# A change to a kernel

A Trainium2 kernel in Tile for eight cores. Each change is traced through the code before it is run; then its result is given, and at the end why.

## The reference

~~~python
import numpy as np
import jax
import jax.numpy as jnp
def _softmax(x, axis=-1):
    return jax.nn.softmax(x, axis=axis)
def _gelu(x):
    return jax.nn.gelu(x, approximate=True)
def _silu(x):
    return jax.nn.silu(x)
def _sigmoid(x):
    return jax.nn.sigmoid(x)
def _layernorm(x, axis=-1, eps=1e-05):
    m = jnp.mean(x, axis=axis, keepdims=True)
    v = jnp.var(x, axis=axis, keepdims=True)
    return (x - m) / jnp.sqrt(v + eps)
def _scatter_add(tgt, idx, src, axis=0):
    return tgt.at[idx].add(src)
def _segment_sum(src, seg, n):
    return jax.ops.segment_sum(src, seg, n)
kernel_name = 'mk_prb_d1_jaxref_r4_805a1b'
def setup_float32(seed: int=0):
    np.random.seed(seed)
    _w = jnp.asarray
    def _L0_attn_setup():
        import jax, jax.numpy as jnp
        import numpy as np
        E, H, W = (256, 16, 64)
        D = E // H
        def _rmsnorm(t, w):
            eps = jnp.finfo(t.dtype).eps
            return t * jax.lax.rsqrt(jnp.mean(t * t, axis=-1, keepdims=True) + eps) * w
        key = jax.random.key(0)
        ks = jax.random.split(key, 11)
        B, T = (2, 512)
        s = 1.0 / np.sqrt(E)
        return {'x': jax.random.normal(ks[0], (B, T, E), jnp.float32), 'wq': jax.random.normal(ks[1], (E, E), jnp.float32) * s, 'bq': jnp.zeros((E,), jnp.float32), 'wk': jax.random.normal(ks[2], (E, E), jnp.float32) * s, 'bk': jnp.zeros((E,), jnp.float32), 'wv': jax.random.normal(ks[3], (E, E), jnp.float32) * s, 'bv': jnp.zeros((E,), jnp.float32), 'wo': jax.random.normal(ks[4], (E, E), jnp.float32) * s, 'bo': jnp.zeros((E,), jnp.float32), 'qn_w': jnp.ones((D,), jnp.float32), 'kn_w': jnp.ones((D,), jnp.float32)}
    _L0_attn_in = _L0_attn_setup()
    def _L0_ffn_setup():
        import jax, jax.numpy as jnp
        import numpy as np
        B, T, D, FF, E, TOP_K = (8, 512, 256, 1024, 8, 2)
        key = jax.random.key(0)
        kx, kr, k1, k2 = jax.random.split(key, 4)
        x = jax.random.normal(kx, (B, T, D), dtype=jnp.float32)
        Wr = jax.random.normal(kr, (E, D), dtype=jnp.float32) * 0.02
        W1 = jax.random.normal(k1, (E, D, FF), dtype=jnp.float32) * 0.02
        W2 = jax.random.normal(k2, (E, FF, D), dtype=jnp.float32) * 0.02
        return {'x': x, 'Wr': Wr, 'W1': W1, 'W2': W2}
    _L0_ffn_in = _L0_ffn_setup()
    _d = {'L0_attn_x': _L0_attn_in['x'], 'L0_attn_wq': _L0_attn_in['wq'], 'L0_attn_bq': _L0_attn_in['bq'], 'L0_attn_wk': _L0_attn_in['wk'], 'L0_attn_bk': _L0_attn_in['bk'], 'L0_attn_wv': _L0_attn_in['wv'], 'L0_attn_bv': _L0_attn_in['bv'], 'L0_attn_wo': _L0_attn_in['wo'], 'L0_attn_bo': _L0_attn_in['bo'], 'L0_attn_qn_w': _L0_attn_in['qn_w'], 'L0_attn_kn_w': _L0_attn_in['kn_w'], 'L0_ffn_Wr': _L0_ffn_in['Wr'], 'L0_ffn_W1': _L0_ffn_in['W1'], 'L0_ffn_W2': _L0_ffn_in['W2']}
    _x0 = _d['L0_attn_x']
    _d['L0_attn_x'] = jax.random.normal(jax.random.fold_in(jax.random.key(0), 1), (8, 1024, 256), dtype=_x0.dtype)
    del _x0
    return _d
def reference_float32(L0_attn_x, L0_attn_wq, L0_attn_bq, L0_attn_wk, L0_attn_bk, L0_attn_wv, L0_attn_bv, L0_attn_wo, L0_attn_bo, L0_attn_qn_w, L0_attn_kn_w, L0_ffn_Wr, L0_ffn_W1, L0_ffn_W2):
    def _L0_attn_ref(x, wq, bq, wk, bk, wv, bv, wo, bo, qn_w, kn_w):
        import jax, jax.numpy as jnp
        import numpy as np
        E, H, W = (256, 16, 64)
        D = E // H
        def _rmsnorm(t, w):
            eps = jnp.finfo(t.dtype).eps
            return t * jax.lax.rsqrt(jnp.mean(t * t, axis=-1, keepdims=True) + eps) * w
        B, T, _ = x.shape
        q = (x @ wq + bq).reshape(B, T, H, D).transpose(0, 2, 1, 3)
        k = (x @ wk + bk).reshape(B, T, H, D).transpose(0, 2, 1, 3)
        v = (x @ wv + bv).reshape(B, T, H, D).transpose(0, 2, 1, 3)
        q = _rmsnorm(q, qn_w)
        k = _rmsnorm(k, kn_w)
        scores = jnp.einsum('bhqd,bhkd->bhqk', q, k) / jnp.sqrt(jnp.float32(D))
        row = jnp.arange(T)[:, None]
        col = jnp.arange(T)[None, :]
        invalid = (col > row) | (row - col >= W)
        neg_inf = jnp.float32(-jnp.inf)
        scores = jnp.where(invalid, neg_inf, scores)
        masked_attn = jnp.where(invalid, 0.0, jax.nn.softmax(scores, axis=-1))
        gene_means = jnp.mean(jax.nn.sigmoid(masked_attn), axis=-1)
        denom = gene_means + 0.5
        sum_inv = jnp.sum(1.0 / denom, axis=2, keepdims=True)
        fitness = 1.0 / (denom * sum_inv)
        scores = scores + jnp.log(fitness)[..., None]
        attn = jax.nn.softmax(scores, axis=-1)
        out = jnp.einsum('bhqk,bhkd->bhqd', attn, v)
        out = out.transpose(0, 2, 1, 3).reshape(B, T, E)
        return out @ wo + bo
    def _L0_ffn_ref(x, Wr, W1, W2):
        import jax, jax.numpy as jnp
        import numpy as np
        B, T, D, FF, E, TOP_K = (8, 512, 256, 1024, 8, 2)
        Bs, Ts, Ds = x.shape
        Ne = Wr.shape[0]
        xf = x.reshape(-1, Ds)
        N = xf.shape[0]
        logits = xf @ Wr.T
        topk_vals, topk_idx = jax.lax.top_k(logits, TOP_K)
        w = jax.nn.softmax(topk_vals.astype(jnp.float32), axis=-1).astype(x.dtype)
        idx_flat = topk_idx.reshape(-1)
        w_flat = w.reshape(-1)
        sort_idx = jnp.argsort(idx_flat)
        rev = sort_idx // TOP_K
        sw = w_flat[sort_idx]
        perm = xf[rev]
        S = perm.shape[0]
        chunks = perm.reshape(Ne, S // Ne, Ds)
        h = jax.nn.gelu(jnp.einsum('ecd,edf->ecf', chunks, W1), approximate=False)
        eo = jnp.einsum('ecf,efd->ecd', h, W2).reshape(S, Ds)
        out = jnp.zeros((N, Ds), dtype=x.dtype).at[rev].add(eo * sw[:, None])
        return out.reshape(Bs, Ts, Ds)
    x = L0_attn_x
    xn = _layernorm(x, axis=-1)
    x = x + _L0_attn_ref(xn, L0_attn_wq, L0_attn_bq, L0_attn_wk, L0_attn_bk, L0_attn_wv, L0_attn_bv, L0_attn_wo, L0_attn_bo, L0_attn_qn_w, L0_attn_kn_w) + _L0_ffn_ref(xn, L0_ffn_Wr, L0_ffn_W1, L0_ffn_W2)
    return x
_drawn_inputs = setup_float32
def setup_float32(seed=0):
    import zlib
    import numpy as np
    out = dict(_drawn_inputs(seed))
    spreads = {'L0_attn_bq': (0.0, 0.479),
     'L0_attn_bk': (0.0, 0.8),
     'L0_attn_bv': (0.0, 0.1),
     'L0_attn_bo': (0.0, 0.1),
     'L0_attn_qn_w': (1.0, 0.6),
     'L0_attn_kn_w': (1.0, 0.2)}
    factors = {}
    for name, (base, spread) in spreads.items():
        noise = np.random.default_rng([zlib.crc32(name.encode()), seed]).standard_normal(out[name].shape)
        drawn = base * np.exp(spread * noise) if base else spread * noise
        out[name] = jnp.asarray(drawn.astype(out[name].dtype))
    for name, factor in factors.items():
        out[name] = (out[name] * factor).astype(out[name].dtype)
    return out
def setup_inputs():
    return {k: jnp.asarray(v).astype(jnp.bfloat16) for k, v in setup_float32(0).items()}
def reference(**inputs):
    out = reference_float32(**{k: v.astype(jnp.float32) for k, v in inputs.items()})
    return jax.tree.map(lambda v: v.astype(jnp.bfloat16), out)
~~~

## The kernel

This version passes the check below. Parts that the changes do not touch are left out, as marked.

~~~python
import numpy as np
from contextlib import ExitStack
from concourse import mybir, bass
from concourse.libnrt import PhysicalAddress, get_dma_mask_from_physical, logical_to_physical_core_id
BF = mybir.dt.bfloat16
F32 = mybir.dt.float32
I32 = mybir.dt.int32
U32 = mybir.dt.uint32
ACT = mybir.ActivationFunctionType
OP = mybir.AluOpType
AX = mybir.AxisListType
NT = (5, 3)
T0 = (0, 5)
ROWS = (1280, 768)
CAP = (384, 256)
GRID = (512, 256)
SAFE = 60.0
def input_shard_spec():
    return {"L0_attn_x": (("core_a", "core_b", "hbm"), None, None)}
def _consts():
    import ml_dtypes
    p = np.arange(128)
    ident = np.eye(128)
    upper = (p[:, None] < p[None, :]).astype(float)
# ... lines 25 to 34 stand in the diff
    lA = np.tile(inval[:, 0:32].T, (4, 1))
    lB = np.tile(inval[:, 32:64].T, (4, 1))
    rsel = np.tile(np.eye(32), (4, 8))
    cb = np.concatenate([ident, upper, ones, blkA, blkT, lA, lB, rsel], 1).astype(ml_dtypes.bfloat16)
# ... lines 39 to 47 stand in the diff
    return np.concatenate([cb[:, 0:128], cfb, cb[:, 128:]], 1), cf.shape[1], np.ascontiguousarray(rk)
def kernel(tc, ins, outs):
    nc = tc.nc
    V, A, P, T, SP = nc.vector, nc.scalar, nc.gpsimd, nc.tensor, nc.sync
    with ExitStack() as es:
        es.enter_context(tc.manual_schedule(engines={mybir.EngineType.PE, mybir.EngineType.Activation, mybir.EngineType.DVE, mybir.EngineType.SP}))
        _body(tc, ins, outs, es, nc, V, A, P, T, SP)
def _body(tc, ins, outs, es, nc, V, A, P, T, SP):
    x = ins["L0_attn_x"]
    out = outs[0]
    W1 = ins["L0_ffn_W1"]
    W2 = ins["L0_ffn_W2"]
    G = [list(range(8))]
    cbn, ncf, rkn = _consts()
    cbd = nc.inline_tensor(cbn, name="cbd")
    rkd = nc.inline_tensor(rkn, name="rkd")
    cp = es.enter_context(tc.sbuf_pool(name="c", bufs=1))
    at_es = ExitStack()
# ... lines 66 to 79 stand in the diff
    xs = cp.tile([128, 8, 256], BF, name="xs")
    xv = x[0].rearrange("(t p) d -> p t d", p=128)
    c1 = 128 + 2 * ncf
    SP.dma_start(out=xs[:, 0:4, :], in_=xv[:, 0:4, :])
    A.dma_start(out=cb[:, 0:c1], in_=cbd[:, 0:c1])
    SP.dma_start(out=xs[:, 4:8, :], in_=xv[:, 4:8, :])
    wr = cp.tile([8, 256], BF, name="wr")
    A.dma_start(out=wr[:], in_=ins["L0_ffn_Wr"][:, :])
    SP.dma_start(out=cb[:, c1:], in_=cbd[:, c1:])
    wq = cp.tile([128, 4, 2, 256], BF, name="wq")
    vec = cp.tile([6, 128], BF, name="vec")
    qk_n = cp.tile([1, 32], BF, name="qk_n")
    bo = cp.tile([1, 256], BF, name="bo")
    rk = cp.tile([128, 8], F32, name="rk")
    for i, nm in enumerate(("wq", "wk", "wv", "wo")):
        SP.dma_start(out=wq[:, i], in_=ins["L0_attn_" + nm].rearrange("(k p) f -> p k f", p=128))
    for i, nm in enumerate(("bq", "bk", "bv")):
        A.dma_start(out=vec[2 * i:2 * i + 2, :], in_=ins["L0_attn_" + nm].rearrange("(g p) -> g p", p=128))
    SP.dma_start(out=qk_n[:, 0:16], in_=ins["L0_attn_qn_w"].rearrange("(o f) -> o f", o=1))
    SP.dma_start(out=qk_n[:, 16:32], in_=ins["L0_attn_kn_w"].rearrange("(o f) -> o f", o=1))
    SP.dma_start(out=bo[:], in_=ins["L0_attn_bo"].rearrange("(o f) -> o f", o=1))
    pid = SP.partition_id()
    SP.dma_start(out=rk[:], in_=rkd[bass.ds(pid, 1), :, :].rearrange("o p r -> p (o r)"))
    w1 = cp.tile([128, 16384], BF, name="w1")
    w2 = cp.tile([128, 16384], BF, name="w2")
    wlist = [(e, k) for e in range(8) for k in range(2)]
    def load_next(gated=True):
        if not wlist:
            return
        e, k = wlist.pop(0)
        dst = (w1, w2)[k][:, e * 2048:(e + 1) * 2048]
        if gated:
            V.memset(dst[0:1, 0:2].bitcast(U32), 0)
# ... lines 113 to 124 stand in the diff
            T.matmul(zb[:], lhsT=zt[:, 0:128], rhs=zt[:], start=True, stop=True)
    xnT = ap.tile([128, 2, 1024], BF, name="xnT", bufs=1)
    kT = ap.tile([128, 2, 1088], BF, name="kT", bufs=1)
    va = ap.tile([128, 8, 16, 17], BF, name="va", bufs=1)
    vs = ap.tile([128, 8, 16, 17], BF, name="vs", bufs=1)
    V.memset(kT[:, :, 0:64], 0.0)
    V.memset(va[:, :, :, 16:17], 1.0)
    V.memset(vs[0:64, 0, :, :], 0.0)
    sg = ap.tile([128, 3, 2, 640], BF, name="sg", bufs=1)
    P.memset(sg[:].rearrange("p t k f -> p (t k f)").bitcast(U32), 0)
    recv = [cp.tile([128, 8, 256], BF, name=f"recv{t}") for t in range(8)]
    for t in range(8):
        P.memset(recv[t][:].rearrange("p r f -> p (r f)").bitcast(U32), 0)
    st = cp.tile([128, 8, 6], F32, name="st")
    mv = cp.tile([128, 8, 2], F32, name="mv")
    xT = ap.tile([128, 2, 1024], BF, name="xT", tag="pe", bufs=2)
    wrT = cp.tile([128, 2, 8], BF, name="wrT")
    rstd = cp.tile([128, 8], F32, name="rstd")
    xn = ap.tile([128, 5, 256], BF, name="xn", bufs=1)
    def xrow(t):
        return xn[:, t, :] if t < 5 else sg[:, t - 5, 0, 0:256]
    def transposes(c, row):
        ps = midb()
        for k in range(2):
            for t in range(4):
                T.transpose(ps[:, k * 512 + t * 128:k * 512 + (t + 1) * 128], row(4 * c + t)[:, k * 128:(k + 1) * 128], ident)
        return ps[:, :].rearrange("p (k f) -> p k f", k=2)
    def stats_pair(t):
        V.bn_stats(out=st[:, t, :], in_=xs[:, t, :])
        V.bn_stats(out=st[:, t + 1, :], in_=xs[:, t + 1, :])
        V.bn_aggr(out=mv[:, t, :], in_=st[:, t, :])
        V.bn_aggr(out=mv[:, t + 1, :], in_=st[:, t + 1, :])
    def root(c):
        A.activation(rstd[:, 4 * c:4 * c + 4], mv[:, 4 * c:4 * c + 4, 1], ACT.Ln, bias=epsl[:, 0:1])
        A.activation(rstd[:, 4 * c:4 * c + 4], rstd[:, 4 * c:4 * c + 4], ACT.Exp, scale=-0.5)
    def normed(t):
        V.tensor_scalar(xrow(t), xs[:, t, :], mv[:, t, 0:1], rstd[:, t:t + 1], OP.subtract, OP.mult)
    pw = midb()
# ... lines 163 to 182 stand in the diff
            T.matmul(pl[:, t * 8:t * 8 + 8], lhsT=xT[:, k, t * 128:(t + 1) * 128], rhs=wrT[:, k, :], start=(k == 0), stop=(k == 1))
    for k in range(2):
        T.matmul(pl[:, 64:72], lhsT=ones, rhs=wrT[:, k, :], start=(k == 0), stop=(k == 1))
    S3 = [128, 8, 8]
    L = cp.tile(S3, F32, name="L")
    tmp = cp.tile(S3, F32, name="tmp")
    oh = [cp.tile(S3, F32, name=f"oh{k}") for k in range(2)]
    lv = cp.tile([128, 2, 8], F32, name="lv")
    rm = cp.tile([128, 8], F32, name="rm")
    M = cp.tile([128, 8, 8], BF, name="M")
    Mp = cp.tile([128, 8, 8], BF, name="Mp")
    Mt = cp.tile([128, 2, 8], BF, name="Mt")
    cnt = cp.tile([128, 2, 8], F32, name="cnt")
    loff = cp.tile([128, 2, 8], F32, name="loff")
    cum = cp.tile([128, 8, 8], F32, name="cum")
    lpos = cp.tile([128, 2, 8], F32, name="lpos")
    sidx = cp.tile([128, 2, 8], I32, name="sidx")
    tmp2 = cp.tile([128, 2, 8, 8], F32, name="tmp2")
    V.memset(Mp[:], 0.0)
    def routing():
        V.tensor_tensor(tmp[:], mv[:, :, 0:1].to_broadcast(S3), pl[:, 64:72].unsqueeze(1).to_broadcast(S3), OP.mult)
        yield
        V.tensor_tensor(L[:], pl[:, 0:64].rearrange("p (t e) -> p t e", e=8), tmp[:], OP.subtract)
        yield
        for k in range(2):
            V.tensor_reduce(lv[:, k, :], L[:], AX.X, OP.max)
            yield
            V.tensor_tensor(tmp[:], L[:], lv[:, k, :].unsqueeze(2).to_broadcast(S3), OP.is_equal)
            yield
            V.tensor_tensor(tmp[:], tmp[:], rev.unsqueeze(1).to_broadcast(S3), OP.mult)
            yield
            V.tensor_reduce(rm[:], tmp[:], AX.X, OP.max)
            yield
            V.tensor_tensor(oh[k][:], rev.unsqueeze(1).to_broadcast(S3), rm[:].unsqueeze(2).to_broadcast(S3), OP.is_equal)
            yield
            if k == 0:
                V.scalar_tensor_tensor(L[:], oh[0][:], -1e30, L[:], OP.mult, OP.add)
                yield
        V.tensor_tensor(M[:], oh[0][:], oh[1][:], OP.add)
        yield
        for j in range(5):
            for h in range(2):
                t = T0[h] + j
                if j < NT[h]:
                    dst = Mp[:, t + 1, :] if j + 1 < NT[h] else Mt[:, h, :]
                    V.tensor_tensor(dst, Mp[:, t, :], M[:, t, :], OP.add)
            yield
        T.matmul(pc[:, 64:80], lhsT=ones, rhs=Mt[:].rearrange("p h e -> p (h e)"), start=True, stop=True)
        T.matmul(pc[:, 0:64], lhsT=upper, rhs=M[:].rearrange("p t e -> p (t e)"), start=True, stop=False)
        T.matmul(pc[:, 0:64], lhsT=ones, rhs=Mp[:].rearrange("p t e -> p (t e)"), start=False, stop=True)
        V.tensor_copy(cnt[:].rearrange("p h e -> p (h e)"), pc[:, 64:80])
        yield
        V.tensor_tensor_scan(loff[:].rearrange("p h e -> p (h e)"), scanm, cnt[:].rearrange("p h e -> p (h e)"), 0.0, OP.mult, OP.add)
        yield
        V.tensor_tensor(loff[:], loff[:], cnt[:], OP.subtract)
        yield
        for h in range(2):
            a, n = T0[h], NT[h]
            V.tensor_tensor(cum[:, a:a + n, :], pc[:, 8 * a:8 * (a + n)].rearrange("p (t e) -> p t e", e=8),
                            loff[:, h, :].unsqueeze(1).to_broadcast([128, n, 8]), OP.add)
        yield
        for k in range(2):
            V.tensor_tensor(tmp2[:, k], oh[k][:], cum[:], OP.mult)
        yield
        V.tensor_reduce(lpos[:], tmp2[:], AX.X, OP.add)
# ... lines 248 to 266 stand in the diff
    vb = cp.tile([128, 4], F32, name="vb")
    bvT = cp.tile([128, 2], BF, name="bvT")
# ... lines 269 to 312 stand in the diff
            c0 = (2 * t2 + u) * 128
            for k in range(2):
                T.matmul(ps[:, u * 256:(u + 1) * 256], lhsT=xnT[:, k, c0:c0 + 128], rhs=wq[:, 2, k, :], start=(k == 0), stop=(k == 1))
        A.copy(va[:, 2 * t2:2 * t2 + 2, :, 0:16].rearrange("p t h d -> p (t h) d"), ps[:].rearrange("p (th d) -> p th d", d=16))
    def v_shift(c):
        lo = max(4 * c, 1)
        SP.dma_start(out=vs[64:128, 4 * c:4 * c + 4, :, :], in_=va[0:64, 4 * c:4 * c + 4, :, :])
        SP.dma_start(out=vs[0:64, lo:4 * c + 4, :, :], in_=va[64:128, lo - 1:4 * c + 3, :, :])
    at = cp.tile([128, 2, 1024], BF, name="at")
    pes, pos, aos = {}, {}, {}
    def scores(t, half):
        rs = (2 * half, 2 * half + 1)
        for u in range(2):
            b = 2 * t + u
            for g in range(2):
                for r in rs:
                    T.matmul(mids[r][:, u * 256 + g * 128:u * 256 + g * 128 + 128], lhsT=kT[32 * r:32 * r + 32, g, 64 * b:64 * b + 128],
                             rhs=qx[32 * r:32 * r + 32, g, :, 64 * b:64 * b + 64], start=(u == 0 and g == 0), stop=False)
        for m in range(2):
            for r in rs:
                T.matmul(mids[r][:].rearrange("p (c q) -> p c q", q=64)[:, :, m * 32:m * 32 + 32], lhsT=lAB[32 * r:32 * r + 32, m * 128:m * 128 + 128],
# ... lines 334 to 341 stand in the diff
        pv = pes[t][:].rearrange("p (r u g e q) -> p r u g e q", r=4, u=2, g=2, e=2)
        for r in (2 * half, 2 * half + 1):
            for g in range(2):
                for e in range(2):
                    hd = g * 8 + 2 * r + e
                    for u in range(2):
                        T.matmul(pos[t][u * 64:u * 64 + 64, hd * 17:hd * 17 + 17], lhsT=pv[:, r, u, g, e, :], rhs=(va if u else vs)[:, t, hd, :], start=True, stop=True)
    def at_norm(t):
        pov = pos[t][:, 0:272].rearrange("p (h d) -> p h d", d=17)
        ri = ap.tile([128, 16], F32, name="ri")
        V.reciprocal(ri[:], pov[:, :, 16])
        yield
        aos[t] = ap.tile([128, 16, 16], BF, name="ao")
# ... lines 355 to 361 stand in the diff
    xres = cp.tile([128, 8, 256], F32, name="xres")
    def wo_tile(t):
        ps = mid()
        for k in range(2):
            T.matmul(ps[:, 0:256], lhsT=at[:, k, t * 128:(t + 1) * 128], rhs=wq[:, 3, k, :], start=(k == 0), stop=(k == 1))
        V.tensor_tensor(xres[:, t, :], ps[:, 0:256], xres[:, t, :], OP.add)
    def gates():
        V.tensor_tensor(wt[:, 1, :], lv[:, 1, :], lv[:, 0, :], OP.subtract)
        yield
        V.tensor_tensor(wt[:, 1, :], wt[:, 1, :], rstd[:], OP.mult)
        yield
        A.activation(wt[:, 1, :], wt[:, 1, :], ACT.Exp)
        V.tensor_scalar(wt[:, 0, :], wt[:, 1, :], 1.0, None, OP.add)
        yield
        V.reciprocal(wt[:, 0, :], wt[:, 0, :])
        yield
        V.tensor_tensor(wt[:, 1, :], wt[:, 1, :], wt[:, 0, :], OP.mult)
        yield
        for t in range(3):
            P.tensor_copy(sg[:, t, 1, 0:256], sg[:, t, 0, 0:256])
            for k in range(2):
                P.tensor_scalar(sg[:, t, k, 256 + 128 * t:384 + 128 * t], ident, wt[:, k, 5 + t:6 + t], None, OP.mult)
    xsd = [dp.tile([1280, 256], BF, name="xsd0"), dp.tile([768, 640], BF, name="xsd1")]
    def scatter(h):
        for t in range(T0[h], T0[h] + NT[h]):
            for k in range(2):
                src = xn[:, t, :] if h == 0 else sg[:, t - 5, k, :]
                i = P.indirect_dma_start(out=xsd[h][:, :], out_offset=bass.IndirectOffsetOnAxis(ap=sidx[:, k, t:t + 1], axis=0), in_=src, in_offset=None)
                tc.declare_no_dep(i.ins, group=f"scat{h}", reason="the rows of two scatters are disjoint")
                tc.add_to_no_dep_group(f"scat{h}", i.ins)
    allc = cp.tile([128, 8, 16], F32, name="allc")
    cre = cp.tile([128, 8, 8], F32, name="cre")
    tot = cp.tile([128, 8], F32, name="tot")
    base = cp.tile([128, 2, 8], F32, name="base")
    eoff = cp.tile([128, 8], F32, name="eoff")
    BT = cp.tile([128, 2, 9, 8], F32, name="BT")
    B = cp.tile([128, 2, 9], F32, name="B")
    w = cp.tile([128, 2, 8], F32, name="w")
    wc = cp.tile([128, 2, 8], F32, name="wc")
    tab = cp.tile([128, 2, 2, 8], I32, name="tab")
    def chunks():
        V.tensor_tensor(cre[:], allc[:, :, 0:8], allc[:, :, 8:16], OP.add)
        yield
        V.tensor_reduce(tot[:], cre[:].rearrange("p r e -> p e r"), AX.X, OP.add)
        V.tensor_tensor(cre[:], cre[:], rk[:].unsqueeze(2).to_broadcast([128, 8, 8]), OP.mult)
        yield
        V.tensor_reduce(base[:, 0, :], cre[:].rearrange("p r e -> p e r"), AX.X, OP.add)
        V.tensor_tensor_scan(eoff[:], scanm[:, 0:8], tot[:], 0.0, OP.mult, OP.add)
        yield
        V.tensor_tensor(eoff[:], eoff[:], tot[:], OP.subtract)
        yield
        V.tensor_tensor(base[:, 0, :], base[:, 0, :], eoff[:], OP.add)
        yield
        V.tensor_tensor(base[:, 1, :], base[:, 0, :], cnt[:, 0, :], OP.add)
        yield
        S9 = [128, 9, 8]
        for h in range(2):
            V.tensor_tensor(BT[:, h], j2048.unsqueeze(2).to_broadcast(S9), base[:, h, :].unsqueeze(1).to_broadcast(S9), OP.subtract)
        yield
        for h in range(2):
            V.scalar_tensor_tensor(BT[:, h], BT[:, h], 0.0, cnt[:, h, :].unsqueeze(1).to_broadcast(S9), OP.max, OP.min)
        yield
        V.tensor_reduce(B[:], BT[:], AX.X, OP.add)
        yield
        V.tensor_tensor(w[:], B[:, :, 1:9], B[:, :, 0:8], OP.subtract)
        V.tensor_copy(tab[:, 0], B[:, :, 0:8])
        yield
        for h in range(2):
            V.tensor_scalar(wc[:, h], w[:, h], 1.0, float(CAP[h]), OP.max, OP.min)
        yield
        V.tensor_copy(tab[:, 1], wc[:])
    def paced(n):
        k = 0
        while True:
            k += 1
            if k % n == 0:
                load_next()
            yield
    def run(*gens):
        gens = list(gens)
        while gens:
            for g_ in list(gens):
                try:
                    next(g_)
                except StopIteration:
                    gens.remove(g_)
    pvv = midb()
# ... lines 449 to 517 stand in the diff
        for c in range(0, n, 4):
            m = min(4, n - c)
            ps = midb()
            for k in range(2):
                for t in range(m):
                    T.transpose(ps[:, k * 512 + t * 128:k * 512 + (t + 1) * 128], xg[h][:, c + t, k * 128:(k + 1) * 128], ident)
            V.tensor_copy(xgT[h][:, :, c * 128:(c + m) * 128], ps[:].rearrange("p (k f) -> p k f", k=2)[:, :, 0:m * 128])
            yield
    er = iter([0])
    se = second()
    for t in range(11):
        if t < 8:
            scores(t, 0)
        if 1 <= t <= 8:
            av(t - 1, 0)
        if t < 8:
            load_next()
        if t < 8:
            scores(t, 1)
        if 1 <= t <= 8:
# ... lines 538 to 547 stand in the diff
            wo_tile(t - 3)
        if t == 6:
            er = expert_rows(0)
        if t == 9:
            for _ in er:
                pass
            er = expert_rows(1)
        if t >= 6:
            next(er, None)
    for _ in se:
        pass
    for _ in er:
        pass
    while wlist:
        load_next()
    ydr = dp.tile([ROWS[0], 256], BF, name="ydr")
    at_es.close()
    wk = es.enter_context(tc.sbuf_pool(name="wk", bufs=2, reuse_waits="tile"))
    pq = es.enter_context(tc.psum_pool(name="pq", bufs=1, reuse_waits="tile"))
    bigs = [pq.tile([128, 1024], F32, name=f"big{i}") for i in range(2)]
    mids = [pq.tile([128, 512], F32, name=f"md{i}") for i in range(4)]
    rng[:] = [0, 4]
    for z in mids:
        T.matmul(z[:], lhsT=zt[:, 0:128], rhs=zt[:], start=True, stop=True)
    yT = [wk.tile([128, 2, ROWS[h] + CAP[h]], BF, name=f"yT{h}", bufs=1) for h in range(2)]
    srT = [T.shape_register(i) for i in range(4)]
    srA = [A.shape_register(i) for i in range(4)]
    slots = [(h, e) for h in range(2) for e in range(8)]
    state = {}
    def slot_pre(i):
        h, e = slots[i]
        cap, grid = CAP[h], GRID[h]
        cs = V.value_load(tab[0:1, 0, h, e:e + 1], min_val=0, max_val=ROWS[h])
        wp = T.value_load(tab[0:1, 1, h, e:e + 1], min_val=1, max_val=cap)
        wa = A.value_load(tab[0:1, 1, h, e:e + 1], min_val=1, max_val=cap)
        sr, sa = srT[i % 4], srA[i % 4]
        T.move_shape([sr], [[(1, wp)]])
        A.move_shape([sa], [[(1, wa), (grid, 1024 // grid)]])
        xc = wk.tile([128, 2, cap], BF, name=f"xc{h}")
        V.tensor_copy(xc[:], xgT[h][:, :, bass.ds(cs, cap)])
        hs = wk.tile([128, 8 * grid], BF, name="hs", tag="hs", padded_shape=[128, 4096])
        state[i] = (hs, cs, sr, sa, xc)
    def slot_w1(i):
        h, e = slots[i]
        cap, grid = CAP[h], GRID[h]
        hs, cs, sr, sa, xc = state[i]
        nb = 1024 // grid
        for f0 in range(0, 8, nb):
            ph = bigs[(f0 // nb) % 2]
            for f in range(nb):
                for k in range(2):
                    o = e * 2048 + k * 1024 + (f0 + f) * 128
                    T.matmul(ph[:, f * grid:f * grid + cap].shape_from_register(sr), lhsT=w1[:, o:o + 128],
                             rhs=xc[:, k, :].shape_from_register(sr), start=(k == 0), stop=(k == 1))
            A.activation(hs[:, f0 * grid:(f0 + nb) * grid].shape_from_register(sa), ph[:].shape_from_register(sa), ACT.Gelu)
            yield
            if nb == 4:
                yield
    def slot_w2(i):
        h, e = slots[i]
        cap, grid = CAP[h], GRID[h]
        hs, cs, sr, sa, xc = state[i]
        for dk in range(2):
            if h == 0 or dk == 0:
                py = mid()
            o_ = 0 if h == 0 else dk * 256
            for f in range(8):
                o = e * 2048 + f * 256 + dk * 128
                T.matmul(py[:, o_:o_ + cap].shape_from_register(sr), lhsT=w2[:, o:o + 128], rhs=hs[:, f * grid:f * grid + cap].shape_from_register(sr), start=(f == 0), stop=(f == 7))
                if f == 3:
                    yield
            if h == 0:
                V.tensor_copy(yT[h][:, dk, bass.ds(cs, cap)], py[:, 0:cap])
            yield
        if h == 1:
            V.tensor_copy(yT[h][:, :, bass.ds(cs, cap)], py[:].rearrange("p (k f) -> p k f", k=2))
    def y_rows(h, c, m, ys):
        ps = midb()
        for t in range(m):
            for dk in range(2):
                T.transpose(ps[:, t * 256 + dk * 128:t * 256 + dk * 128 + 128], yT[h][:, dk, (c + t) * 128:(c + t + 1) * 128], ident)
        A.copy(ys.rearrange("p t d -> p (t d)"), ps[:, 0:m * 256])
# ... lines 630 to 635 left out
    def rank_arm(i):
        for arm in tc.SwitchCoreId([mybir.EngineType.Pool]):
# ... lines 638 to 641 left out
            if r == 0:
# ... lines 643 to 646 left out
                cc.wait_inc(cc.sems[i], n, acquire=[recv[i][:]])
            else:
                cc.remote_dma(recv[i][:, r, :], recv[i][:, 0, :], remote_sem=cc.sems[i], pid=pa.pnc, routing_id=pa.rid, dma_engine_mask=mk)
    def write_out(t):
        SP.dma_start(out=out[:, t * 128:(t + 1) * 128, :].rearrange("r p d -> p r d"), in_=recv[t][:])
    def gather_tile(t):
        yg = []
        for k in range(2):
            y = wk.tile([128, 256], BF, name=f"yg{k}", bufs=5)
            P.indirect_dma_start(out=y[:], out_offset=None, in_=ydr[:, :], in_offset=bass.IndirectOffsetOnAxis(ap=sidx[:, k, t:t + 1], axis=0))
            yg.append(y)
        return yg
    def combine_tile(t, yg):
        acc = wk.tile([128, 256], F32, name="acc")
        V.scalar_tensor_tensor(acc[:], yg[0][:], wt[:, 0, t:t + 1], xres[:, t, :], OP.mult, OP.add)
        V.scalar_tensor_tensor(recv[t][:, 0, :], yg[1][:], wt[:, 1, t:t + 1], acc[:], OP.mult, OP.add)
    slot_pre(0)
    for i in range(17):
        if i < 15:
            slot_pre(i + 1)
        run(*([slot_w1(i)] if i < 16 else []), *([slot_w2(i - 1)] if i > 0 else []))
# ... lines 668 to 674 left out
    ys1 = wk.tile([128, 6, 256], BF, name="ys1", bufs=1)
    y_rows(1, 0, 4, ys1[:, 0:4, :])
    y_rows(1, 4, 2, ys1[:, 4:6, :])
    for t in range(3):
        ps = mid()
        for c in range(6):
            T.matmul(ps[:, 0:256], lhsT=xg[1][:, c, 256 + 128 * t:384 + 128 * t], rhs=ys1[:, c, :], start=(c == 0), stop=(c == 5))
        V.tensor_tensor(recv[5 + t][:, 0, :], ps[:, 0:256], xres[:, 5 + t, :], OP.add)
# ... lines 683 to 685 left out
~~~

## The check

Each version is built for the chip and then run in the instruction-level simulator with its race detector on. The run must end, and the outputs must be finite and agree with the reference within bounds. A version can fail by a data race, a semaphore race, a deadlock, NaN or inf, wrong values, a read of memory that it has not written, or a refusal by the build. The simulator fills memory that was never written with NaN and refuses most reads of bytes that still belong to an earlier tile. Tile gives a tile its slot at its first write; tiles of one tag take their slots in the order in which the code first writes them, while other ready work may be reordered; a deadlock over slots is found when the kernel is built.

## Change 1, to the kernel above

~~~diff
--- before.py
+++ after.py
@@ -25,10 +25,12 @@
     ones = np.ones((128, 128))
     blkA = np.zeros((128, 32))
     blkA[p, p // 16] = 1.0
-    blkT = np.zeros((128, 128))
+    blkT = np.zeros((128, 3, 128))
     for j in range(4):
         for h in range(8):
-            blkT[32 * j + h, 16 * h:16 * h + 16] = 1.0
+            blkT[32 * j + h, 0, 16 * h:16 * h + 16] = 1.0
+            blkT[32 * j + h, 1 + h % 2, 16 * h:16 * h + 16] = 1.0
+    blkT = blkT.reshape(128, 384)
     q = np.arange(64)
     mask = np.where(p[:, None] < 64, p[:, None] > q[None, :], (p[:, None] - 64) <= q[None, :])
     inval = np.where(mask, 0.0, -30000.0)
@@ -39,9 +41,8 @@
     rev = np.tile(8.0 - np.arange(8), (128, 1))
     j2048 = np.tile(2048.0 * np.arange(9), (128, 1))
     scanm = np.tile((np.arange(16) % 8 != 0).astype(float), (128, 1))
-    par = np.stack([(p // 16) % 2 == 0, (p // 16) % 2 == 1], 1).astype(float)
     eps = np.tile(np.array([1e-5, np.finfo(np.float32).eps]), (128, 1))
-    cf = np.concatenate([rev, j2048, scanm, par, eps], 1).astype(np.float32)
+    cf = np.concatenate([rev, j2048, scanm, eps], 1).astype(np.float32)
     cfb = np.ascontiguousarray(cf).view(ml_dtypes.bfloat16)
     rk = (np.arange(8)[None, :] < np.arange(8)[:, None]).astype(np.float32)
     rk = np.repeat(rk[:, None, :], 128, 1)
@@ -66,14 +67,15 @@
     ap = at_es.enter_context(tc.sbuf_pool(name="ap", bufs=2))
     dp = es.enter_context(tc.tile_pool(name="d", bufs=1, space=bass.MemoryType.DRAM))
     pp = at_es.enter_context(tc.psum_pool(name="pp", bufs=1))
-    mids = [pp.tile([128, 512], F32, name=f"mid{i}") for i in range(8)]
+    sc = [pp.tile([128, 1024], F32, name=f"sc{i}") for i in range(2)]
+    mids = [sc[i // 2][:, (i % 2) * 512:(i % 2) * 512 + 512] for i in range(4)] + [pp.tile([128, 512], F32, name=f"mid{i}")[:] for i in range(4, 8)]
     rot = [0]
     rng = [0, 8]
     def mid():
         rot[0] += 1
         return mids[rng[0] + rot[0] % (rng[1] - rng[0])]
     def midb():
-        return mid()[:].bitcast(BF)
+        return mid().bitcast(BF)
     A.preload_act_table_set("natural_log_exp_and_others")
     NCB = cbn.shape[1]
     cb = cp.tile([128, NCB], BF, name="cb")
@@ -113,12 +115,12 @@
         SP.dma_start(out=dst.rearrange("p (k f) -> p k f", k=(2, 8)[k]), in_=(W1, W2)[k][e].rearrange("(k p) f -> p k f", p=128))
     ident = cb[:, 0:128]
     cf = cb[:, 128:c1].bitcast(F32)
-    rev, j2048, scanm, par, epsl = cf[:, 0:8], cf[:, 8:17], cf[:, 17:33], cf[:, 33:35], cf[:, 35:37]
-    upper, ones, blkA, blkT, lAB, rsel = cb[:, c1:c1 + 128], cb[:, c1 + 128:c1 + 256], cb[:, c1 + 256:c1 + 288], cb[:, c1 + 288:c1 + 416], cb[:, c1 + 416:c1 + 672], cb[:, c1 + 672:c1 + 928]
+    rev, j2048, scanm, epsl = cf[:, 0:8], cf[:, 8:17], cf[:, 17:33], cf[:, 33:35]
+    upper, ones, blkA, blkT, lAB, rsel = cb[:, c1:c1 + 128], cb[:, c1 + 128:c1 + 256], cb[:, c1 + 256:c1 + 288], cb[:, c1 + 288:c1 + 672], cb[:, c1 + 672:c1 + 928], cb[:, c1 + 928:c1 + 1184]
     zt = cp.tile([128, 512], BF, name="zt")
     V.memset(zt[:].bitcast(U32), 0)
     for i in range(8):
-        T.matmul(mids[i][:], lhsT=zt[:, 0:128], rhs=zt[:], start=True, stop=True)
+        T.matmul(mids[i], lhsT=zt[:, 0:128], rhs=zt[:], start=True, stop=True)
     def warm(n):
         zb = mid()
         for i in range(n):
@@ -163,20 +165,20 @@
     for k in range(2):
         T.transpose(pw[:, k * 8:k * 8 + 8], wr[:, k * 128:(k + 1) * 128], ident[0:8, 0:8])
     pst = [transposes(c, lambda t: xs[:, t, :]) for c in range(2)]
-    warm(4)
+    warm(2)
     stats_pair(0)
     stats_pair(2)
     root(0)
     A.copy(xT[:, :, 0:512], pst[0])
-    A.copy(xT[:, :, 512:1024], pst[1])
     V.tensor_copy(wrT[:].rearrange("p k e -> p (k e)"), pw[:, 0:16])
     stats_pair(4)
     for t in range(4):
         normed(t)
     pn = transposes(0, xrow)
+    A.copy(xT[:, :, 512:1024], pst[1])
+    V.tensor_copy(xnT[:, :, 0:512], pn)
     stats_pair(6)
     root(1)
-    V.tensor_copy(xnT[:, :, 0:512], pn)
     pl = mid()
     for t in range(8):
         for k in range(2):
@@ -248,19 +250,13 @@
         yield
         V.tensor_copy(sidx[:], lpos[:])
     def side_work():
-        for t in range(4, 8):
-            normed(t)
-            yield
-        pn = transposes(1, xrow)
         V.scalar_tensor_tensor(prod[:], qk_n[:, 0:16].unsqueeze(1).to_broadcast([1, 8, 16]), 0.25, qk_n[:, 16:32].unsqueeze(1).to_broadcast([1, 8, 16]), OP.mult, OP.mult)
-        yield
-        V.tensor_copy(xnT[:, :, 512:1024], pn)
         yield
         ps = mid()
         T.matmul(ps[:, 0:1], lhsT=prod[:].rearrange("o a b -> o (a b)"), rhs=one1[:], start=True, stop=True)
         V.tensor_reduce(bnd[:, 0:1], prod[:].rearrange("o a b -> o (a b)"), AX.X, OP.max, apply_absolute_value=True)
         yield
-        V.tensor_scalar(blkw[:], par, ps[:, 0:1], None, OP.mult)
+        V.tensor_copy(blkw[:], ps[:, 0:1])
         yield
         V.tensor_scalar(bnd[:, 1:2], bnd[:, 0:1], SAFE / 16.0, None, OP.is_le)
         yield
@@ -269,44 +265,46 @@
     prod = cp.tile([1, 8, 16], F32, name="prod")
     one1 = cp.tile([1, 1], F32, name="one1")
     V.memset(one1[:], 1.0)
-    blkw = cp.tile([128, 2], F32, name="blkw")
+    blkw = cp.tile([128, 1], F32, name="blkw")
     bnd = cp.tile([1, 2], F32, name="bnd")
     wt = cp.tile([128, 2, 8], F32, name="wt")
     qx = ap.tile([128, 2, 2, 1024], BF, name="qx", bufs=1)
     qb = {}
     sss = {}
-    def qk_mm(c, hi=4, lo=0):
-        for j in range(lo, hi):
+    def qk_mm(c, js):
+        for j in js:
             ps = mid()
             for k in range(2):
                 T.matmul(ps[:], lhsT=wq[:, j // 2, k, (j % 2) * 128:(j % 2) * 128 + 128], rhs=xnT[:, k, c * 512:(c + 1) * 512], start=(k == 0), stop=(k == 1))
-            qb[c, j] = ap.tile([128, 512], BF, name="qb", bufs=8)
+            qb[c, j] = ap.tile([128, 512], BF, name="qb", bufs=5)
             A.activation(qb[c, j][:], ps[:], ACT.Identity, bias=vb[:, j:j + 1])
     def qk_sq(c):
         ss = mid()
-        for j in range(4):
+        for j in (2, 3, 0, 1):
             sq = ap.tile([128, 512], BF, name="sq", bufs=2)
             V.tensor_tensor(sq[:], qb[c, j][:], qb[c, j][:], OP.mult)
             T.matmul(ss[32 * j:32 * j + 32, :], lhsT=blkA, rhs=sq[:], start=True, stop=True)
             yield
         lr = ap.tile([128, 512], F32, name="lr", bufs=1)
-        rr = ap.tile([128, 512], BF, name="rr", bufs=2)
+        rr = ap.tile([128, 512], BF, name="rr", bufs=1)
         A.activation(lr[:], ss[:], ACT.Ln, bias=epsl[:, 1:2], scale=1.0 / 16)
         A.activation(rr[:], lr[:], ACT.Exp, scale=-0.5)
         sss[c] = rr
     def qk_norm(c):
         rr = sss[c]
-        for j in (2, 3, 0, 1):
-            g = j % 2
+        for j in (2, 3):
             bc = mid()
-            T.matmul(bc[:], lhsT=blkT[32 * j:32 * j + 32, :], rhs=rr[32 * j:32 * j + 32, :], start=True, stop=True)
-            if j >= 2:
-                V.tensor_tensor(kT[:, g, 64 + c * 512:64 + (c + 1) * 512], qb[c, j][:], bc[:], OP.mult)
+            T.matmul(bc[:], lhsT=blkT[32 * j:32 * j + 32, 0:128], rhs=rr[32 * j:32 * j + 32, :], start=True, stop=True)
+            V.scalar_tensor_tensor(kT[:, j - 2, 64 + c * 512:64 + (c + 1) * 512], bc[:], blkw[:], qb[c, j][:], OP.mult, OP.mult)
+            yield
+        for j in (0, 1):
+            for e in range(2):
+                bc = mid()
+                T.matmul(bc[:], lhsT=blkT[32 * j:32 * j + 32, 128 + 128 * e:256 + 128 * e], rhs=rr[32 * j:32 * j + 32, :], start=True, stop=True)
+                bs = ap.tile([128, 512], BF, name="bs", bufs=2)
+                A.copy(bs[:], bc[:])
+                V.tensor_tensor(qx[:, j, e, c * 512:(c + 1) * 512], qb[c, j][:], bs[:], OP.mult)
                 yield
-            else:
-                for e in range(2):
-                    V.scalar_tensor_tensor(qx[:, g, e, c * 512:(c + 1) * 512], bc[:], blkw[:, e:e + 1], qb[c, j][:], OP.mult, OP.mult)
-                    yield
     def v_proj(t2):
         ps = mid()
         for u in range(2):
@@ -334,8 +332,7 @@
                          rhs=rsel[32 * r:32 * r + 32, :], start=False, stop=(m == 1))
         if half == 0:
             pes[t] = ap.tile([128, 2048], BF, name="pe", tag="pe", bufs=2)
-        for r in rs:
-            A.activation(pes[t][:, r * 512:(r + 1) * 512], mids[r][:], ACT.Exp)
+        A.activation(pes[t][:, half * 1024:(half + 1) * 1024], sc[half][:], ACT.Exp)
     def av(t, half):
         if half == 0:
             pos[t] = mid()
@@ -355,7 +352,7 @@
         V.tensor_tensor(aos[t][:], pov[:, :, 0:16], ri[:].unsqueeze(2).to_broadcast([128, 16, 16]), OP.mult)
         yield
     def at_tr(t):
-        ps = mid()[:].bitcast(BF)
+        ps = mid().bitcast(BF)
         for k in range(2):
             T.transpose(ps[:, k * 128:(k + 1) * 128], aos[t][:].rearrange("p h d -> p (h d)")[:, k * 128:(k + 1) * 128], ident)
         V.tensor_copy(at[:, :, t * 128:(t + 1) * 128], ps[:, 0:256].rearrange("p (k f) -> p k f", k=2))
@@ -449,69 +446,94 @@
     T.transpose(pvv[:, 0:6], vec[:], ident[0:6, 0:6])
     V.tensor_copy(vb[:], pvv[:, 0:4])
     V.tensor_copy(bvT[:], pvv[:, 4:6])
+    rg, sd = routing(), side_work()
+    def some(n, *gens):
+        for _ in range(n):
+            for g_ in gens:
+                next(g_, None)
     load_next(False)
     load_next(False)
-    qk_mm(0, 2)
-    rg, sd = routing(), side_work()
-    for i in range(13):
-        next(rg)
-        next(sd, None)
-        if i == 4:
-            qk_mm(0, 4, 2)
-        if i == 8:
-            load_next()
-    for _ in sd:
+    qk_mm(0, (2, 3, 0, 1))
+    v_proj(0)
+    some(4, sd, rg)
+    s0 = qk_sq(0)
+    for i in range(4):
+        some(1, s0)
+        some(2, rg)
+    for _ in s0:
         pass
-    v_proj(0)
     v_proj(1)
-    qk_mm(1, 2)
-    pc = mid()
     load_next()
-    run(rg, qk_sq(0))
+    v_shift(0)
     warm(4)
+    some(5, rg)
+    n0 = qk_norm(0)
+    some(6, n0)
+    load_next()
+    pc = mids[7]
+    rng[:] = [4, 7]
     cc = es.enter_context(tc.collective(replica_groups=G, shared_outs=[r[:] for r in recv] + [allc[:]], sems=9))
-    inc = cc.remote_dma_broadcast_einops(allc[:], cnt[:].rearrange("p h e -> p (h e)"), remote_sem=cc.sems[8], repeat="R p f -> S p R f")
-    scatter(0)
-    cc.wait_inc(cc.sems[8], inc, acquire=[allc[:]])
-    v_shift(0)
-    load_next()
-    qk_mm(1, 4, 2)
-    gt, qn = gates(), qk_norm(0)
-    for i in range(6):
-        next(gt, None)
-        next(qn, None)
-        if i % 2:
-            load_next()
-    run(gt, qn)
+    warm(8)
     bo2 = cp.tile([1, 256], BF, name="bo2")
     bob = cp.tile([128, 256], BF, name="bob")
-    ps = mid()
-    for k in range(2):
-        T.matmul(ps[0:1, 0:256], lhsT=bvT[:, k:k + 1], rhs=wq[:, 3, k, :], start=(k == 0), stop=(k == 1))
-    V.tensor_tensor(bo2[:], ps[0:1, 0:256], bo[:], OP.add)
-    T.matmul(ps[:, 256:512], lhsT=ones[0:1, :], rhs=bo2[:], start=True, stop=True)
-    A.copy(bob[:], ps[:, 256:512])
-    for c in range(2):
-        P.tensor_tensor(xres[:, 4 * c:4 * c + 4, :], xs[:, 4 * c:4 * c + 4, :], bob[:].unsqueeze(1).to_broadcast([128, 4, 256]), OP.add)
-    rng[0] = 4
-    v_proj(2)
-    v_proj(3)
-    v_shift(1)
-    warm(8)
+    def out_bias():
+        ps = mid()
+        for k in range(2):
+            T.matmul(ps[0:1, 0:256], lhsT=bvT[:, k:k + 1], rhs=wq[:, 3, k, :], start=(k == 0), stop=(k == 1))
+        V.tensor_tensor(bo2[:], ps[0:1, 0:256], bo[:], OP.add)
+        T.matmul(ps[:, 256:512], lhsT=ones[0:1, :], rhs=bo2[:], start=True, stop=True)
+        A.copy(bob[:], ps[:, 256:512])
+        for c in range(2):
+            P.tensor_tensor(xres[:, 4 * c:4 * c + 4, :], xs[:, 4 * c:4 * c + 4, :], bob[:].unsqueeze(1).to_broadcast([128, 4, 256]), OP.add)
+    def counts():
+        inc = cc.remote_dma_broadcast_einops(allc[:], cnt[:].rearrange("p h e -> p (h e)"), remote_sem=cc.sems[8], repeat="R p f -> S p R f")
+        cc.wait_inc(cc.sems[8], inc, acquire=[allc[:]])
     def second():
-        for _ in qk_sq(1):
-            yield
-        yield
+        gt = gates()
+        for t in range(4, 8):
+            normed(t)
+            yield
+            next(rg, None)
+            yield
+        pn = transposes(1, xrow)
+        A.copy(xnT[:, :, 512:1024], pn)
+        out_bias()
+        for _ in range(4):
+            next(rg, None)
+            next(gt, None)
+            yield
+        for j in (2, 3, 0, 1):
+            qk_mm(1, (j,))
+            next(rg, None)
+            next(gt, None)
+            yield
+        for _ in gt:
+            yield
+        v_proj(2)
+        v_proj(3)
+        v_shift(1)
+        s1 = qk_sq(1)
+        for _ in s1:
+            yield
+            next(rg, None)
+            yield
+        for _ in rg:
+            yield
+        scatter(0)
+        counts()
+        load_rows(0)
+        scatter(1)
+        load_rows(1)
         for _ in qk_norm(1):
             yield
+        rng[1] = 8
         for _ in chunks():
             yield
     xgT = [cp.tile([128, 2, ROWS[h] + CAP[h]], BF, name=f"xgT{h}") for h in range(2)]
     xg = [cp.tile([128, 10, 256], BF, name="xg0"), cp.tile([128, 6, 640], BF, name="xg1")]
     for h in range(2):
         P.memset(xgT[h][:, :, ROWS[h]:], 0.0)
-        if h == 1:
-            scatter(1)
+    def load_rows(h):
         P.dma_start(out=xg[h][:], in_=xsd[h][:, :].rearrange("(t p) d -> p t d", p=128))
     def expert_rows(h):
         n = ROWS[h] // 128
@@ -538,10 +560,10 @@
             av(t - 1, 1)
             for _ in at_norm(t - 1):
                 next(se, None)
-        if t < 3:
+        for _ in range((14, 10, 8, 8, 3, 3, 3, 3, 0, 0, 0)[t]):
+            next(se, None)
+        if t < 4:
             warm(2)
-        for _ in range(5 if t < 3 else 2):
-            next(se, None)
         if 2 <= t <= 9:
             at_tr(t - 2)
         if t >= 3:
~~~

### Trace

1. Hunks in order.
 - `blkT` becomes [128, 384]; `par` leaves `cf`.
 - PSUM: `sc` is two tiles of 1024 F32; `mids[0..3]` are halves of them, `mids[4..7]` are APs. `midb` drops `[:]`.
 - The `cb`/`cf` slices are recut; the warm-up matmul takes `mids[i]`.
 - Prologue: `warm(2)`; the copy of `pst[1]` moves behind `pn`.
 - `side_work` loses `normed(4..7)`; `blkw` is [128, 1].
 - `qk_mm` takes a list; `qb` has 5 bufs, `rr` has 1. `qk_norm` scales K by `blkw` and masks Q by `blkT`, through a new tile `bs`.
 - `scores` does one exp per half.
 - Body: new order, `pc = mids[7]`, `rng` [4,7]; routing, gates, scatters, counts and chunk 1 go into `second()`. The loop's pacing changes.

2. Constants. `cf` has 8+9+16+2 = 35 columns; `epsl` is 33:35. From c1 the widths are 128, 128, 32, 384, 256, 256, with ends 128, 256, 288, 672, 928, 1184, as the slices say. `blkT[32j+h, 1+h%2, 16h:16h+16]` flattens to a full block at 0, even heads at 128 and odd heads at 256. `128 + 128*e` picks the parity that `par` used to pick. This matches.

3. Arithmetic. Is the score unchanged? The matmul gives ps[p] = prod[p%16] = 0.25·qn·kn, and this factor moves from Q to K. The rows of each 32-row group beyond 8 heads hold exp(-0.5·ln(eps)), finite, against zero weights. `rr` is bf16 and each `bc` has at most one nonzero term, so the bf16 `bs` loses nothing. `scalar_tensor_tensor` has one PSUM tensor input, `bc`; `blkw` and `qb` lie in SBUF. Legal and equivalent.

4. Does `pl` survive until routing reads it? Let `pl` be rotation R of 8. `pvv` is R+1, `qk_mm(0, ...)` R+2 to R+5, `v_proj(0)` R+6, and the `ps` of the second `sd` step R+7. Routing reads `pl` in its steps 1 and 2, within `some(4, sd, rg)`. The bank would return at R+8, the `ss` of `qk_sq(0)`, which comes later. It survives by one bank.

5. Is `pc` defined in time? Routing yields 2+6+5+1+5 = 19 times before its matmuls, so `pc` is needed at step 20. Before the assignment it has run 4+8+5 = 17 steps. From there `rng` [4,7] gives banks 4, 5, 6 and leaves 7 to `pc`. In `second`, steps 1 to 8 add 4 routing steps (21), the next loop 4 (25), and the `qk_mm` loop reaches the end, after 25 yields. `rng[1] = 8` comes at `second`'s step 31. Bank 7 is safe.

6. Is chunk 1 ready for `scores(4)`? Steps of `second`: 8 normed, 4, 4 `qk_mm`, then 17 to 24 for `qk_sq(1)`. Step 25 finishes `rr`, runs scatters, counts and loads, and begins `qk_norm(1)`, which ends at step 30. Nexts before t=4: 14, then 2+10, 2+8, 2+8, so 46. `scores(3)` reads kT columns up to 7·64+128 = 576, the end of chunk 0. `chunks` has 11 yields and ends near step 42. `av(4)` needs `v_proj(2)` and `v_shift(1)`, done at step 17. Ready.

7. Three rotating banks: can a live one be overwritten? `pos[t]` is allocated in `av(t,0)` and last read by `at_norm`'s second step; one `second` step lies between. At t=1 that is step 15 (one `mid`), at t=2 step 27 (one `mid`). The heavy step 17, with three `mid` calls, runs after `at_norm(0)`. `ss` is taken at step 17 and read at 25; steps 17 to 26 all run in t=1's loop of ten, with no other `mid` before the Ln read. No overwrite.

8. Slots. `qb` allocates 4 for chunk 0, all used up by `some(6, n0)` since `qk_norm` yields 2+4 times. Chunk 1 takes the fifth slot and three freed ones. `rr` of chunk 1 is first written after chunk 0's last reader in code order. Each `bs` is read by V right after A writes it. No cycle. SBUF: bs +2 KiB, qb −3 KiB, rr −1 KiB, cb about +0.5 KiB, so it shrinks.

9. Two-bank exp. `scores(t, half)` writes `mids[2*half]` and the next, both halves of `sc[half]`; the exp writes `pes` columns half·1024 on, the same `r * 512` layout. Row tiles r=0 and r=1 go to different banks, as the Trainium skill's PSUM page asks, and the advanced-details page allows one instruction to read several banks. The other half's matmuls use other banks. The reader's tile covers both banks, so the next write of `sc[half]` is ordered behind it.

10. New order of producers. `scatter(0)` reads `sidx` (routing ended at step 16 at the latest) and `xn[:, 4]` (steps 1 to 8). `gates` reads `lv[:, 1]` (routing step 9) and `sg[:, t, 0]`; it is first stepped after all `normed`. `counts` sends `cnt`, written at routing step 20. `xg` is loaded after its scatter through the DRAM tile `xsd`. `xres` is written in step 9 and first used by `wo_tile` at t=3. `chunks` waits for `allc`; every core sends before its own wait, so no ring of waits forms. The increment on `cc.sems[8]` has the same single wait.

11. Prologue. `pst[1]` is held across `warm` (one bank) and `pn`; pw, two pst, zb and pn are five of eight banks. A copies before `root(1)`, and V copies `pn` after `normed(0..3)`. No crossed waits.

12. After `at_es.close()`, `mids` is rebuilt from `pq.tile(...)` without `[:]`, and `y_rows` calls `midb`, now `mid().bitcast(BF)` on a tile rather than on an AP. Does a tile offer `bitcast`? The printed lines bitcast only indexed views. The Trainium skill does not say, so this stays a residual build risk, with no proven fault. Other uses (`py[:, ...]`, `ps[:, 0:256]`, `py[:]`) index and work on either.

13. Weighing. Indices, banks and slots all close. The riskiest new access is the bank of `pl`, closed by the count R+7 in `some(4, sd, rg)`; next is `pc`, closed by `rng[:] = [4, 7]`. What remains is the tile `bitcast`, which would be a build refusal. A pass is expected.

Verdict before the run: it passes the check (chance of passing: 69 in 100).

### Result

The version passed the check.

## Why change 1 passed

A near version produced NaN or inf:

~~~text
concourse.bass_interp.WorkerFailure: Worker process crashed during simulation: 1 (exit code 1), 2 (exit code 1), 3 (exit code 1), 4 (exit code 1), 5 (exit code 1), 6 (exit code 1), 7 (exit code 1), 8 (exit code 1)
Worker 1 raised bass_rust.NonfiniteError: xsd0_284 has 327680 nan elements, 100%
(The other workers' errors are in this exception's `raised`, and on stderr.)
~~~

From that version to this one:

~~~diff
--- before.py
+++ after.py
@@ -522,4 +522,7 @@
         scatter(0)
         counts()
+        load_rows(0)
+        scatter(1)
+        load_rows(1)
         for _ in qk_norm(1):
             yield
@@ -531,6 +534,5 @@
     for h in range(2):
         P.memset(xgT[h][:, :, ROWS[h]:], 0.0)
-        if h == 1:
-            scatter(1)
+    def load_rows(h):
         P.dma_start(out=xg[h][:], in_=xsd[h][:, :].rearrange("(t p) d -> p t d", p=128))
     def expert_rows(h):
~~~

The easiest place to break is the order between filling `xsd` and reading it. The change moves `scatter(0)` into `second()`, which runs inside the main loop. The load `P.dma_start(out=xg[h][:], in_=xsd[h][:, :]...)` used to stand in the straight-line `for h in range(2)` block before that loop.

In the passing version the load becomes `load_rows(h)`, and `second()` calls it in the order `scatter(0)`, `counts()`, `load_rows(0)`, `scatter(1)`, `load_rows(1)`. Each load is therefore written after its scatter, and the dependency through the DRAM tile `xsd[h]` makes it wait.

The near version left the load, and `scatter(1)`, in the block before the loop, while `scatter(0)` already sat in the generator. The read of `xsd[0]` was thus written before any write of it. Tile orders accesses as the code writes them, so that read had no producer. The message fits: `xsd0_284 has 327680 nan elements, 100%`, and 1280 × 256 = 327680 is the whole of `xsd0`, none of it yet written. The rule comes from the code's order and from the simulator's NaN fill of unwritten memory.

On a chip. No chip run of this version is shown, and a pass in the simulator leaves that open.

The trace in hindsight. The forecast was right. Step 10 decided it: "`xg` is loaded after its scatter through the DRAM tile `xsd`" is the line that the near version breaks. It was one clause, and step 13 named `pl` as the riskiest access instead.

Step 5's count in "the `qk_mm` loop reaches the end, after 25 yields" holds: `routing` yields 2+6+5+1+5 = 19 times before its matmuls and 5 after them through `tmp2`, then once after the `lpos` reduction, 25 in all. The 26th advance ends it, and 17+4+4+4 = 29 are made by the end of that loop.

Step 10's "routing ended at step 16 at the latest" agrees with that. The pass settles step 12's doubt about `mid().bitcast(BF)` on a tile, which rested on a guess.

To carry over. When a change moves a DRAM tile's writer into a generator that is stepped later, check that every reader of that tile moves behind it in the written order, since a read written first has no producer to wait for.
